# A change to a kernel

A Trainium2 kernel in raw Bass. Each change is traced through the code before it is run; then its result is given, and at the end why.

## The inputs

From the reference program:

~~~python
kernel_name = 'mk_xattn_seq_d4_seqx_r8_c7eb1f'
~~~

The reference program's inputs, by name, type and shape:

~~~text
x: float32 [4, 256, 256]
ctx_2048: float32 [4, 256, 256]
mask_BxS2_ik0: int32 [4, 256]
mask_1x1xSxS2_fc1: float32 [1, 1, 256, 256]
mask_Bx1xSxS2_ff1: float32 [4, 1, 256, 256]
mask_Bx1xSxS2_ff0: float32 [4, 1, 256, 256]
L0_xattn_q_w: float32 [256, 256]
L0_xattn_q_b: float32 [256]
L0_xattn_kv_w: float32 [256, 512]
L0_xattn_kv_b: float32 [512]
L0_xattn_out_w: float32 [256, 256]
L0_xattn_out_b: float32 [256]
L0_xattn_postnorm_w: float32 [256]
L0_xattn_mlp_w1: float32 [256, 1024]
L0_xattn_mlp_b1: float32 [1024]
L0_xattn_mlp_w2: float32 [1024, 256]
L0_xattn_mlp_b2: float32 [256]
L1_xattn_ln1_scale: float32 [256]
L1_xattn_ln1_offset: float32 [256]
L1_xattn_wq1: float32 [256, 2048]
L1_xattn_bq1: float32 [2048]
L1_xattn_wk1: float32 [256, 2048]
L1_xattn_bk1: float32 [2048]
L1_xattn_wv1: float32 [256, 2048]
L1_xattn_bv1: float32 [2048]
L1_xattn_wo1: float32 [2048, 256]
L1_xattn_bo1: float32 [256]
L1_xattn_bias_k1: float32 [1, 1, 16, 128]
L1_xattn_bias_v1: float32 [1, 1, 16, 128]
L1_xattn_ln2_scale: float32 [256]
L1_xattn_ln2_offset: float32 [256]
L1_xattn_wq2: float32 [256, 2048]
L1_xattn_bq2: float32 [2048]
L1_xattn_wk2: float32 [256, 2048]
L1_xattn_bk2: float32 [2048]
L1_xattn_wv2: float32 [256, 2048]
L1_xattn_bv2: float32 [2048]
L1_xattn_wo2: float32 [2048, 256]
L1_xattn_bo2: float32 [256]
L1_xattn_bias_k2: float32 [1, 1, 16, 128]
L1_xattn_bias_v2: float32 [1, 1, 16, 128]
L1_xattn_ln_mlp_scale: float32 [256]
L1_xattn_ln_mlp_offset: float32 [256]
L1_xattn_w_fc1: float32 [256, 1024]
L1_xattn_b_fc1: float32 [1024]
L1_xattn_w_fc2: float32 [1024, 256]
L1_xattn_b_fc2: float32 [256]
L2_xattn_ln1_s: float32 [256]
L2_xattn_ln1_b: float32 [256]
L2_xattn_w_qkv: float32 [256, 768]
L2_xattn_b_qkv: float32 [768]
L2_xattn_w_ao: float32 [256, 256]
L2_xattn_b_ao: float32 [256]
L2_xattn_ln2_s: float32 [256]
L2_xattn_ln2_b: float32 [256]
L2_xattn_w_q: float32 [256, 256]
L2_xattn_b_q: float32 [256]
L2_xattn_w_kv: float32 [256, 512]
L2_xattn_b_kv: float32 [512]
L2_xattn_w_co: float32 [256, 256]
L2_xattn_b_co: float32 [256]
L2_xattn_ln3_s: float32 [256]
L2_xattn_ln3_b: float32 [256]
L2_xattn_w1: float32 [256, 1024]
L2_xattn_b1: float32 [1024]
L2_xattn_w2: float32 [1024, 256]
L2_xattn_b2: float32 [256]
L3_xattn_Wq: float32 [256, 256]
L3_xattn_bq: float32 [256]
L3_xattn_Wk: float32 [256, 64]
L3_xattn_bk: float32 [64]
L3_xattn_Wv: float32 [256, 64]
L3_xattn_bv: float32 [64]
L3_xattn_Wo: float32 [256, 256]
L3_xattn_bo: float32 [256]
L3_xattn_gamma: float32 [256]
L3_xattn_beta: float32 [256]
~~~

## The kernel

This version passes the check below. Parts that the changes do not touch are left out, as marked.

~~~python
from contextlib import ExitStack
import concourse.bass as bass
from concourse import mybir
ALU = mybir.AluOpType
ACT = mybir.ActivationFunctionType
AX = mybir.AxisListType
F32 = mybir.dt.float32
I32 = mybir.dt.int32
P = 128
B = 4
T = 256
D = 256
KT = D // P
QT = T // P
F = 4 * D
FT = F // P
QUAD = 4
# ... lines 18 to 27 left out
KQ_BANK, T_BANK, PV_BANK, V_BANK, Y_BANK = 2, 4, 6, 7, [3, 5]
# ... lines 29 to 40 left out
    def at(self, name, turn, k=0):
        return turn * self.per[name] + (self.base[name] + k)
# ... lines 43 to 47 left out
        self.before, self.norm = before, norm
        self.qcol, self.kcol = "q" + name, "k" + name
class Small:
    def __init__(self, name, parts, kv=KT, res=2, kinds="mult", scale=1.0, turn_lag=4, copy_lag=4,
                 vector_copies=(), host=None):
        self.name, self.parts, self.kv, self.res, self.kinds, self.scale = name, parts, kv, res, kinds, scale
        self.vector_copies, self.turn_lag, self.copy_lag, self.host = vector_copies, turn_lag, copy_lag, host
        self.dh = SLOT // res
# ... lines 56 to 58 left out
        self.units = QUAD * self.vqs
        self.count = len(parts) * self.units
        self.tiles = 2 * len(parts)
        self.ktiles = 2 if res == 2 else 1
        self.vw = 256 if res == 2 else 64
        self.uses = self._bank_uses()
# ... lines 65 to 73 left out
    def y_slot(self, p):
        return self.tile_slot(2 * p + 1) + 4
    def norm_slot(self, p):
        return self.y_slot(p) + 6
    def after(self, slot):
        return slot - 1 if self.kinds == "mult" else slot | (QUAD - 1)
    def invert_slot(self, tile):
        return (tile + 1) * self.units // 2 + (1 if self.kinds == "mult" else 3)
    def last_slot(self):
        return self.norm_slot(len(self.parts) - 1) | (QUAD - 1)
    def loads(self):
        return ["q"] + [f"k{i}" for i in range(2 if self.kv == 4 else 1)] + [f"v{i}" for i in range(self.kv // 2)]
    def projected(self, slot):
        p, s = divmod(slot, self.units)
# ... lines 88 to 94 stand in the diff
        for slot in range(self.last_slot() + 1):
            out += [("n", p) for p in self.normed(slot)]
            out += [("y", p) for p in range(len(self.parts)) if self.y_slot(p) == slot]
            out += self.projected(slot)
        return out
    def use(self, what, p):
        return self.uses.index((what, p))
# ... lines 102 to 115 stand in the diff
        mine = sum(self.by_vector(x) == self.by_vector(u) for x in range(u + 1))
        return ("a_toutv" if self.by_vector(u) else "a_tout"), mine
SMALL = [
    Small("0", [Part("0", b, "v0", "o0", 0, False, None, "l0") for b in range(B)], kv=4, kinds="add", scale=1.0 / 16,
# ... lines 120 to 126 left out
NORMS = dict(
    l0=("rms", 1e-6, "post", None, "v"), l11=("ln", 1e-5, "ln1s", "ln1o", "s"), l12=("ln", 1e-5, "ln2s", "ln2o", "s"),
    l1m=("ln", 1e-5, "lnms", "lnmo", "s"), l21=("ln", 1e-5, "l2s1", "l2b1", "s"),
    l22=("ln", 1e-5, "l2s2", "l2b2", "s"), l23=("ln", 1e-5, "l2s3", "l2b3", "s"), l3t=("raw", 0.0, None, None, "s"),
    l3=("last", 1e-6, None, None, None))
# ... lines 132 to 134 left out
def build(nc, a):
    ctx = ExitStack()
    with ctx:
# ... lines 138 to 140 left out
        def sem(name):
            if name not in sems:
                sems[name] = ctx.enter_context(nc.semaphore(name))
            return sems[name]
        bank = [ctx.enter_context(nc.psum_tensor(f"bank{i}", [P, 512], F32)) for i in range(8)]
        x_rows = sb("x_rows", [P, B * QT, D])
        y_rows = sb("y_rows", [P, B * QT, D])
# ... lines 148 to 151 left out
        marks = {2: sb("marks2", [P, 2]), 4: sb("marks4", [P, 4])}
# ... lines 153 to 159 left out
        g_qkv = [sb("g_qkv", [P, 3, KT, H1 * P])]
# ... lines 161 to 166 left out
        q_res = sb("q_res", [P, 2, 8, T])
# ... lines 168 to 175 left out
        recips = sb("recips", [P, 2, QT, P])
        recip = sb("recip", [P, QT, 16])
# ... lines 178 to 186 left out
        v1 = flat[:, 4 * K1:4 * K1 + 2048].rearrange("p (u t d) -> p u t d", u=2, t=QT)
        pT1 = pT[:, 0:2, :].rearrange("p h (t q) -> p h t q", t=QT)
# ... lines 189 to 194 stand in the diff
        h1T = pT[:, 0:4, :].rearrange("p a (t q) -> p (a t) q", t=2)
        bn = sb("bn", [P, QT, 6])
# ... lines 197 to 199 left out
        def col(name, i):
            return cols[:, COL_AT[name] + i:COL_AT[name] + i + 1]
# ... lines 202 to 213 left out
        def small_stage(c):
            units, tiles, copies = c.count, c.tiles, sum(c.by_vector(u) for u in range(c.count))
# ... lines 216 to 222 stand in the diff
        def norm_stage(name):
            kind, by = NORMS[name][0], NORMS[name][4]
            n = B * (kind != "raw")
            return stage(1, dict(l_bn=n, l_aggr=n, l_ms=B * (kind == "rms"), l_eps=n, l_rstd=n, l_z=n,
                                 l_t=B * (kind != "last"), l_hs=B * (by == "s"), l_hv=B * (by == "v"),
# ... lines 228 to 236 left out
        S = {}
# ... lines 238 to 247 left out
        def end(st, name, turns=1):
            return S[st].base[name] + turns * S[st].per[name]
        def added(eng, st, b):
            eng.wait_ge(sem("r_add"), ADDED.index((st, b)) + 1)
        def rows_turned(eng, name, b):
            s = "l_h" + NORMS[name][4]
            eng.wait_ge(sem(s), S[name].at(s, 0, b + 1))
        block = ctx.enter_context(nc.Block())
        @block.sync
        def _(sp):
            def load(dst, src, name):
                sp.dma_start(dst, src).then_inc(sem(name), 16)
# ... lines 260 to 278 left out
            def group_weights(j, g):
                bs, side = S[f"b1{j}"], g % 2
                before, n = (bs, g - 1) if g >= 2 else (S["b11"], G1 - 1 + g) if j == 2 else (None, 0)
                if before:
                    sp.wait_ge(sem("b_kqp"), before.at("b_kqp", 0, n * HEADS // G1))
                    sp.wait_ge(sem("b_vp"), before.at("b_vp", 0, n * 2 * B))
                load(g_qkv[side][:, :, :, :], a[f"g{j}"][g], f"c_qkv{side}")
                if before:
                    sp.wait_ge(sem("b_v"), before.at("b_v", 0, n * 2 * B))
                load(g_bv[:, side, :], a[f"gbv{j}"][g].to_broadcast([P, H1 * P]), f"c_bv{side}")
                if before:
                    sp.wait_ge(sem("b_yh"), before.at("b_yh", 0, n * HEADS // G1))
                    sp.wait_ge(sem("c_key"), before.at("c_key", 0, n))
# ... lines 292 to 299 left out
            sp.wait_ge(sem("a_scores"), end("a0", "a_scores"))
            group_weights(1, 1)
            sp.wait_ge(sem("m_y"), end("m0", "m_y", B))
# ... lines 303 to 305 left out
            sp.wait_ge(sem("a_yout"), end("a0", "a_yout"))
# ... lines 307 to 309 left out
            a2, a3, n2, n3 = S["a2"], S["a3"], SMALL[1].units, SMALL[2].units
# ... lines 311 to 330 left out
        def _(pe):
            mm = nc.tensor.matmul
            def turn_rows(name, b, out):
                if NORMS[name][0] == "raw":
                    pe.wait_ge(sem("m_out"), S["m2"].at("m_out", b, 1))
                else:
                    pe.wait_ge(sem("l_z"), S[name].at("l_z", 0, b + 1))
                src = x_rows if NORMS[name][0] == "raw" else z
# ... lines 339 to 342 left out
                last.then_inc(sem("l_t"), 1)
            def attention(c):
                st = S["a" + c.name]
                def keys(p, k, t):
                    x = c.parts[p]
                    src = hT if x.self_kv or t >= QT else ctxT
                    return src[:, x.b, k, t % QT * P:(t % QT + 1) * P]
# ... lines 350 to 357 left out
                def project(what, p, n):
# ... lines 359 to 374 left out
                    elif what[0] == "k":
# ... lines 376 to 378 left out
                        src = [ctxT, hT][n] if c.kv == 4 else hT if x.self_kv else ctxT
                        if i < c.ktiles:
# ... lines 381 to 383 left out
                            if i == c.ktiles - 1 and c.kv != 4:
                                last.then_inc(sem("a_proj"), 1)
# ... lines 386 to 389 left out
                    if n == 1 and (what[0] != "k" or c.kv == 4):
                        last.then_inc(sem("a_proj"), 1)
                def scores(first):
# ... lines 393 to 395 left out
                    for part in range(QT // c.halves):
                        for u in range(first, first + QUAD):
# ... lines 398 to 403 left out
                            if part == QT // c.halves - 1:
                                last.then_inc(sem("a_scores"), 1)
# ... lines 406 to 416 left out
                def times_v(vq):
# ... lines 418 to 422 left out
                    if vq % c.vqs == 0:
                        pe.wait_ge(sem("a_pout"), st.at("a_pout", 0, c.evacuated(c.loads()[-1], vq // c.vqs)[1]))
                    if first == 0 and tile > 0:
                        pe.wait_ge(sem("a_oout"), st.at("a_oout", 0, tile))
# ... lines 427 to 438 left out
                def reciprocals(tile):
                    pe.wait_ge(sem("a_recip"), st.at("a_recip", 0, tile + 1))
# ... lines 441 to 443 left out
                    last.then_inc(sem("a_rt"), 1)
                def outputs(p, q):
                    if q == 0:
                        free(c.use("y", p))
                        pe.wait_ge(sem("a_oout"), st.at("a_oout", 0, 2 * p + 2))
# ... lines 449 to 452 left out
                    if q == 1:
                        last.then_inc(sem("a_proj"), 1)
                def slot(s):
                    if s < c.count and s % QUAD == 0:
# ... lines 457 to 468 stand in the diff
                        turn_rows(name, b, bank[7])
                    for vq in range(c.count // QUAD):
# ... lines 471 to 477 left out
                    for p in range(len(c.parts)):
                        for q in range(QT):
                            if c.y_slot(p) + q == s:
                                outputs(p, q)
# ... lines 482 to 492 stand in the diff
                    for f in range(FT + 2):
                        if b == 0 and after:
                            for s in {1: [2, 3], 2: [4, 5, 6], 4: [7, 8, 9, 10, 11],
                                      8: range(12, c.last_slot() - c.count + 1)}.get(f, []):
                                after(c.count + s)
                        elif b == 0 and f == 8:
                            turn_rows(before, B - 1, bank[7])
                        elif b >= 1 and f == NORM_AT:
                            if b == 1:
                                rows_turned(pe, before, B - 1)
# ... lines 503 to 508 stand in the diff
                            pe.wait_ge(sem("m_gelu"), st.since("m_gelu", b, f - 3))
                            if b == 0 and f == 2 and n == 1:
                                pe.wait_ge(sem("b_yout"), end("b12", "b_yout"))
                            if b == 0 and f == 0 and n != 1:
                                pe.wait_ge(sem("a_max"), end("a" + c.name, "a_max"))
# ... lines 514 to 517 left out
                        if f >= 2:
                            if f == 2:
                                pe.wait_ge(sem("m_out"), st.at("m_out", b))
                                if b == 0 and n != 1:
                                    for name in ("a_tout", "a_toutv"):
                                        pe.wait_ge(sem(name), end("a" + c.name, name))
# ... lines 524 to 528 left out
            def wide(j, before, own):
# ... lines 530 to 548 left out
                def values(u, t):
                    g, b = divmod(u, B)
                    if u % B == 0:
                        weights("c_qkv", g, 16)
                    pe.wait_ge(sem("b_v"), st.at("b_v", 0, 2 * u + t))
                    for k in range(KT):
                        last = mm(bank[V_BANK][:, :], ctxT[:, b, k, t * P:(t + 1) * P], g_qkv[g % 2][:, 2, k, :],
                                  start=(k == 0), stop=(k == KT - 1))
                    last.then_inc(sem("b_vp"), 1)
# ... lines 558 to 571 left out
                def times_v(n):
# ... lines 573 to 576 left out
                    pe.wait_ge(sem("b_oout"), st.at("b_oout", 0, n))
# ... lines 578 to 581 left out
                def project(n):
                    u, h = divmod(n, H1)
                    g, b = divmod(u, B)
                    if n % (B * H1) == 0:
                        weights("c_o", g, 32)
                    if h == 0:
                        pe.wait_ge(sem("b_yout"), st.at("b_yout", 0, u))
                    pe.wait_ge(sem("b_oout"), st.at("b_oout", 0, n + 1))
                    with_key = h == H1 - 1 and g == G1 - 1
                    for q in range(QT):
                        last = mm(bank[Y_BANK[q]][:, 0:D], oT1[:, n % H1, q * P:(q + 1) * P], g_o[g % 2][:, h, :],
                                  start=(h == 0), stop=(h == H1 - 1 and not with_key))
                    if with_key:
                        pe.wait_ge(sem("d_tout"), st.at("d_tout", 0, b + 1))
                        pe.wait_ge(sem("c_keyout"), st.at("c_keyout", 0, G1))
                        for q in range(QT):
                            last = mm(bank[Y_BANK[q]][:, 0:D], p_keyT[:, b, q * P:(q + 1) * P], key_out[:, :],
                                      start=False, stop=True)
                    last.then_inc(sem("b_yh"), 1)
# ... lines 601 to 614 left out
                if j == 1:
                    pe.wait_ge(sem("m_gelu"), end("m0", "m_gelu", B))
# ... lines 617 to 624 left out
                if j == 1:
                    pe.wait_ge(sem("m_out"), end("m0", "m_out", B))
                for n in range(HEADS):
# ... lines 628 to 656 left out
                    if h == H1 - 1 and u > UNITS - B:
# ... lines 658 to 661 left out
                        turn_rows(own, u - (UNITS - B) - 1, bank[V_BANK])
                rows_turned(pe, own, B - 2)
                learned_weights(B - 1)
# ... lines 665 to 693 stand in the diff
        def _(act):
            def take_rows(name, b, src):
                kind, eps, scale, offset, by = NORMS[name]
                act.wait_ge(sem("l_t"), S[name].at("l_t", 0, b + 1))
                for k in range(KT):
                    last = nc.scalar.activation(hT[:, b, k, :], src[:, k * T:(k + 1) * T], ACT.Identity,
# ... lines 700 to 714 stand in the diff
                        for i in range(c.ktiles):
# ... lines 716 to 727 stand in the diff
                        last = nc.scalar.activation(s, s, ACT.Exp, bias=negmax[:, u % PROBS, k:k + 1], scale=-1.0,
                                                    accum_out=sums[:, tile % 2, q, j * c.res + r:j * c.res + r + 1])
                    last.then_inc(sem("a_exp"), 1)
                def turned(u):
                    act.wait_ge(sem("a_t"), st.at("a_t", 0, u + 1))
# ... lines 733 to 741 stand in the diff
                    if slot < c.count:
                        exps(slot)
                    ahead = slot - 1 + c.turn_lag - c.copy_lag
                    for p in [p for x in range(ahead if slot else 0, ahead + 1) for p in c.normed(x)]:
                        name, b = (c.host, B - 1) if p < 0 else (c.parts[p].norm, c.parts[p].b)
# ... lines 747 to 755 stand in the diff
                    for f in range(FT):
                        act.wait_ge(sem("m_h"), st.at("m_h", b, f + 1))
                        nc.scalar.activation(h1T[:, f, :], bank[f % 4][:, 0:T], gelu,
                                             bias=col(f"b1{n}", f)).then_inc(sem("m_gelu"), 1)
                        if b >= 1 and f == NORM_AT + 1:
# ... lines 761 to 766 stand in the diff
                def kq(n):
                    u, h = divmod(n, H1)
# ... lines 769 to 772 left out
                    src = bank[KQ_BANK]
# ... lines 774 to 777 left out
                def exps(n):
# ... lines 779 to 781 left out
                    for q in range(QT):
                        last = nc.scalar.activation(probs1[:, n % 2, q, :], bank[q][:, 0:K1], ACT.Exp,
                                                    bias=stats1[:, n % 2, 1, q:q + 1], scale=scale,
# ... lines 785 to 798 left out
                for n in range(HEADS):
# ... lines 800 to 809 left out
                    if h == H1 - 1 and u > UNITS - B:
                        take_rows(own, u - (UNITS - B) - 1, bank[V_BANK])
                learned_weights(B - 1)
            act.wait_ge(sem("s_first"), 80)
            attention(SMALL[0])
# ... lines 815 to 823 stand in the diff
        @block.vector
        def _(dve):
            v = nc.vector
            def row_stats(name, b, src):
# ... lines 828 to 840 left out
                if kind == "rms":
                    v.tensor_tensor(ms[:, at], mv[:, at, 0], mv[:, at, 0], ALU.mult).then_inc(sem("l_ms"), 1)
# ... lines 843 to 847 left out
            def norm_rows(name, b, src):
                kind = NORMS[name][0]
                st = S[name]
                if kind == "raw":
                    return
                if kind == "last":
                    for q in range(b * QT, (b + 1) * QT):
                        last = v.scalar_tensor_tensor(z[:, q, :], src[:, q, :], mv[:, q, 0:1], row("gamma"),
                                                      ALU.subtract, ALU.mult)
                    last.then_inc(sem("l_z"), 1)
                dve.wait_ge(sem("l_rstd"), st.at("l_rstd", 0, b + 1))
                if kind == "last":
                    dve.wait_ge(sem("l_z"), st.at("l_z", 0, b + 1))
                for q in range(b * QT, (b + 1) * QT):
                    if kind == "rms":
                        last = v.tensor_scalar(z[:, q, :], src[:, q, :], rstd[:, q:q + 1], None, ALU.mult)
                    elif kind == "ln":
                        last = v.tensor_scalar(z[:, q, :], src[:, q, :], mv[:, q, 0:1], rstd[:, q:q + 1],
                                               ALU.subtract, ALU.mult)
                    else:
                        last = v.scalar_tensor_tensor(z[:, q, :], z[:, q, :], rstd[:, q:q + 1], row("beta"),
                                                      ALU.mult, ALU.add)
                last.then_inc(sem("l_out" if kind == "last" else "l_z"), 1)
            def take_rows(name, b, src):
                kind, eps, scale, offset, by = NORMS[name]
                dve.wait_ge(sem("l_t"), S[name].at("l_t", 0, b + 1))
# ... lines 874 to 882 stand in the diff
                    if p >= 2:
                        dve.wait_ge(sem("a_scores"), st.at("a_scores", 0, (p - 1) * c.units))
                    src = bank[c.bank_of(m)]
                    for i in range(KT):
                        for r in range(c.res):
                            last = v.tensor_scalar(q_res[:, p % 2, i * c.res + r, :], src[:, i * T:(i + 1) * T],
                                                   col(c.parts[p].qcol, i), marks[c.res][:, r:r + 1], ALU.add, ALU.mult)
                    last.then_inc(sem("a_pout"), 1)
                def values(what, p):
                    m = c.use(what, p)
                    dve.wait_ge(sem("a_proj"), st.at("a_proj", 0, c.proj(what, p)))
                    if p >= 2:
                        dve.wait_ge(sem("a_pv"), st.at("a_pv", 0, (p - 1) * c.vqs))
                    t = 2 * int(what[1])
                    n, d = c.vw // SLOT, c.dh
                    to = v_two if c.res == 2 else v_four
                    src = bank[c.bank_of(m)][:, :].rearrange("p (t w) -> p t w", t=2)[:, :, 0:c.vw]
                    src = src.rearrange("p t (s r d) -> p t s r d", s=n, r=c.res)
                    add = row(c.parts[p].vrow)[:, 0:c.vw].rearrange("p (s r d) -> p s r d", s=n, r=c.res)
                    for r in range(c.res):
                        for x in range(2):
# ... lines 904 to 909 stand in the diff
                def mask_count(p):
                    return max(p - 2, 1) if c.name == "2" else p + 1
                def times_mask(u):
# ... lines 913 to 915 left out
                    dve.wait_ge(sem("a_scores"), st.at("a_scores", 0, u + 1))
                    if u >= PROBS:
                        dve.wait_ge(sem("a_t"), st.at("a_t", 0, u - PROBS + 1))
                    v.tensor_tensor(probs[:, u % PROBS, :], bank[u % QUAD][:, :],
                                    mask_m[:, mask_side(p), :], ALU.mult).then_inc(sem("a_masked"), 1)
                def maxima(u):
# ... lines 922 to 924 left out
                    else:
                        if u % c.units == 0:
                            dve.wait_ge(sem("a_mask"), st.at("a_mask", 0, mask_count(p)))
                        dve.wait_ge(sem("a_scores"), st.at("a_scores", 0, u + 1))
# ... lines 929 to 931 left out
                    src = out if c.kinds == "mult" else bank[u % QUAD][:, :]
# ... lines 933 to 941 left out
                        dve.wait_ge(sem("a_pv"), st.at("a_pv", 0, (u - TURNED) // QUAD + 1))
                    v.tensor_copy(pT[:, u % TURNED, :], bank[4 + u % 2][:, :]).then_inc(sem("a_toutv"), 1)
# ... lines 944 to 950 stand in the diff
                    for q in range(QT):
                        last = v.tensor_copy(recips[:, tile % 2, q, :].rearrange("p (n d) -> p n d", d=c.dh),
                                             recip[:, q, 0:n].rearrange("p (n o) -> p n o", o=1)
                                             .to_broadcast([P, n, c.dh]))
                    last.then_inc(sem("a_recip"), 1)
                def outputs(tile):
                    dve.wait_ge(sem("a_rt"), st.at("a_rt", 0, tile + 1))
                    v.tensor_copy(recipT[:, :], bank[6][:, T:2 * T]).then_inc(sem("a_rout"), 1)
                    if tile >= 4:
                        dve.wait_ge(sem("a_proj"), st.at("a_proj", 0, c.proj("y", tile // 2 - 2)))
                    dve.wait_ge(sem("a_rout"), st.at("a_rout", 0, tile + 1))
                    v.tensor_tensor(oT[:, tile // 2 % 2, tile % 2, :], bank[6][:, 0:T], recipT[:, :], ALU.mult)\
                        .then_inc(sem("a_oout"), 1)
                def add_outputs(p):
                    x = c.parts[p]
                    added(dve, "a" + x.name, x.b)
                    dve.wait_ge(sem("a_proj"), st.at("a_proj", 0, c.proj("y", p)))
                    yb = dst[:, both(x.b), :]
                    v.tensor_tensor(yb, bank[7][:, :].rearrange("p (q d) -> p q d", q=QT), yb, ALU.add)\
                        .then_inc(sem("a_yout"), 1)
# ... lines 971 to 984 stand in the diff
                for slot in range(c.last_slot() + 1):
                    if slot < c.count:
                        maxima(slot)
# ... lines 988 to 993 stand in the diff
                        if c.invert_slot(tile) == slot:
                            invert(tile)
                        if c.after(c.tile_slot(tile)) == slot:
                            outputs(tile)
                    for p, x in enumerate(c.parts):
                        if c.after(c.y_slot(p) + 1) == slot:
                            add_outputs(p)
                        if c.after(c.y_slot(p) + 1) + 2 == slot:
                            norm_rows(x.norm, x.b, dst)
                        if c.after(c.norm_slot(p)) == slot and NORMS[x.norm][4] == "v":
# ... lines 1004 to 1020 stand in the diff
                        xq = x_rows[:, b * QT + q, :]
                        last = v.tensor_tensor(xq, bank[4 + q][:, 0:D], xq, ALU.add)
                    last.then_inc(sem("m_out"), 1)
                    if NORMS[own][0] != "raw":
                        dve.wait_ge(sem("m_out"), st.at("m_out", b, 1))
                        row_stats(own, b, x_rows)
            def wide(j, before, own):
                st = S[f"b1{j}"]
                scale = P ** -0.5
                def values(u, t):
                    g = u // B
                    dve.wait_ge(sem("b_vp"), st.at("b_vp", 0, 2 * u + t + 1))
                    if u % B == 0 and t == 0:
                        dve.wait_ge(sem(f"c_bv{g % 2}"), st.at(f"c_bv{g % 2}", 0, 16 * (g // 2 + 1)))
                    if u >= 2:
                        dve.wait_ge(sem("b_pv"), st.at("b_pv", 0, (u - 1) * H1))
                    src = bank[V_BANK]
                    v.tensor_tensor(v1[:, u % 2, t, :], src[:, :], g_bv[:, g % 2, :], ALU.add).then_inc(sem("b_v"), 1)
                def maxima(n):
# ... lines 1040 to 1044 left out
                    v.tensor_scalar(stats1[:, n % 2, 1, :], stats1[:, n % 2, 0, :], -scale, None,
                                    ALU.mult).then_inc(sem("b_negmax"), 1)
# ... lines 1047 to 1060 left out
                def outputs(n):
# ... lines 1062 to 1064 left out
                    v.tensor_copy(oT1[:, n % H1, :], bank[PV_BANK][:, 0:T]).then_inc(sem("b_oout"), 1)
# ... lines 1066 to 1108 left out
            dve.wait_ge(sem("s_zero"), 1)
            attention(SMALL[0])
# ... lines 1111 to 1120 stand in the diff
            nc.gpsimd.memset(half[:, :], -0.5).then_inc(sem("s_half"), 1)
            pool.wait_ge(sem("s_half"), 1)
            nc.gpsimd.memset(v_two[:, :, :, :, :], 0.0)
            nc.gpsimd.memset(v_four[:, :, :, :, :], 0.0).then_inc(sem("s_zero"), 1)
            def first_mask(b):
                if b >= 2:
                    pool.wait_ge(sem("a_max"), S["a0"].at("a_max", 0, (b - 1) * SMALL[0].units))
                nc.gpsimd.tensor_scalar(mask_a[:, b % 2, 0:T], mask_i[:, b, :], 0.0, BIG, ALU.is_equal, ALU.mult)\
                    .then_inc(sem("a_mask"), 1)
            def additive(c, what, b):
                st, side = S["a" + c.name], 0 if what == "2" else (b + 1) % 2
                if what == "2":
                    pool.wait_ge(sem("s_m2"), 16)
                else:
                    pool.wait_ge(sem(f"a_maskin{side}"), st.at(f"a_maskin{side}", 0, 16 * (b // 2 + 1)))
                to, of = mask_a[:, side, :], mask_m[:, side, :]
                if c.kinds == "mult":
                    ins = nc.gpsimd.tensor_scalar(to, of, -1.0, 10000.0 / c.scale, ALU.add, ALU.mult)
                else:
                    ins = nc.gpsimd.tensor_scalar(to, of, 1.0 / c.scale, 0.0, ALU.mult, ALU.add)
                ins.then_inc(sem("a_mask"), 1)
            def bias(orow, b, dst=x_rows):
                nc.gpsimd.tensor_tensor(dst[:, both(b), :], x_rows[:, both(b), :], row2(orow),
                                        ALU.add).then_inc(sem("r_add"), 1)
            def power(name, b):
                pool.wait_ge(sem("l_eps"), S[name].at("l_eps", 0, b + 1))
                nc.gpsimd.tensor_tensor(rstd[:, both(b)], ms[:, both(b)], half[:, :], ALU.pow).then_inc(sem("l_rstd"), 1)
            def power_and_bias(name, b, orow):
                power(name, b)
                pool.wait_ge(sem("l_z"), S[name].at("l_z", 0, b + 1))
                bias(orow, b)
# ... lines 1152 to 1160 left out
            pool.wait_ge(sem("s_rows"), 16)
# ... lines 1162 to 1168 left out
            for b in range(B):
                power_and_bias("l11", b, "o1")
            for b in range(B):
# ... lines 1172 to 1201 stand in the diff
        return w.reshape(w.shape[0] // P, P, w.shape[1]).transpose(1, 0, 2)
    def turned(x):
        return x.reshape(B, T, KT, P).transpose(0, 3, 2, 1)
# ... lines 1205 to 1241 left out
    for j in (1, 2):
# ... lines 1243 to 1246 left out
        kv = np.zeros((G1, P, H1, heads), np.float32)
# ... lines 1248 to 1253 left out
    cols = dict(q0=L0["q_b"], k0=kvb0[:, 0], b10=L0["mlp_b1"], post=L0["postnorm_w"], ln1s=L1["ln1_scale"],
# ... lines 1255 to 1257 left out
                b12=L2["b1"], q3=bq3, k3=np.concatenate([bk3, bk3]), bq1=L1["bq1"], bk1=L1["bk1"],
# ... lines 1259 to 1278 left out
~~~

## The check

Each version is built for the chip and then run in the instruction-level simulator with its race detector on. The run must end, and the outputs must be finite and agree with the reference within bounds. A version can fail by a data race, a semaphore race, a deadlock, NaN or inf, wrong values, a read of memory that it has not written, or a refusal by the build. The simulator fills memory that was never written with NaN and refuses most reads of bytes that still belong to an earlier tile. The race detector takes semaphore waits and drains, with what follows from them, as order. Queue order serves between TensorE's matmuls and transposes, except in the row-tile case below; on another engine it does not order a compute instruction's write after an earlier compute instruction's read, whatever the distance. It also counts as data races, when nothing orders them, two engines on one PSUM bank and 32-partition quadrant, reads included; two matmuls from different row tiles of one tiling mode into one bank and quadrant; and two Pool instructions in which different Q7 cores both read or both write the same 16 partitions, the cores being counted from each operand's start partition. A wait on an engine's compute instruction covers its earlier compute instructions. Most reads of SBUF or PSUM bytes last written under another tensor's name are refused, padding included.

## Change 1, to the kernel above

~~~diff
--- before.py
+++ after.py
@@ -88,7 +88,7 @@
         at = [3, 6, 13] if self.kinds == "mult" else [2, 6, 14] if len(self.loads()) == 3 else [2, 6, 14, 22, 26]
         return [(n, p + 1) for n, x in zip(self.loads(), at) if x == s and p + 1 < len(self.parts)]
     def normed(self, slot):
-        got = [-1] if slot == 0 and self.host else []
+        got = [-1] if slot == 10 and self.host else []
         return got + [p for p, x in enumerate(self.parts) if x.norm != "l3" and self.norm_slot(p) == slot]
     def _bank_uses(self):
         out = [(n, 0) for n in self.loads()]
@@ -102,14 +102,18 @@
     def proj(self, what, p):
         return sum(w != "n" for w, _ in self.uses[:self.use(what, p) + 1])
     def bank_of(self, m):
-        return [7, 6, 4, 5, 7][m] if m < len(self.loads()) else 7
+        return ([6, 7, 6] if self.host else [7, 6, 4, 5, 7])[m] if m < len(self.loads()) else 7
     def before(self, m):
         same = [x for x in range(m) if self.bank_of(x) == self.bank_of(m)]
         return self.uses[same[-1]] if same else None
     def evacuated(self, what, p):
-        by_scalar = what[0] == "k"
-        mine = sum(w != "n" and (w[0] == "k") == by_scalar for w, _ in self.uses[:self.use(what, p) + 1])
+        by_scalar = self.by_scalar(what, p)
+        mine = sum(w != "n" and self.by_scalar(w, x) == by_scalar for w, x in self.uses[:self.use(what, p) + 1])
         return ("a_kout" if by_scalar else "a_pout"), mine
+    def by_scalar(self, what, p):
+        return what[0] == "k" or self.spread(what, p)
+    def spread(self, what, p):
+        return what == "q" and p >= 1 and self.host is not None
     def by_vector(self, u):
         return u % 8 in self.vector_copies
     def copied(self, u):
@@ -189,6 +193,8 @@
         p_keyT = pT[0:G1 * H1, 2:4, :].rearrange("p a (h q) -> p (a h) q", h=2)
         oT1 = pT[:, 8:10, :].rearrange("p a (h q) -> p (a h) q", h=2)
         qT1 = pT[:, 10, :].rearrange("p (h q) -> p h q", h=2)
+        q_all = g_qkv[0][:, :, :, :].rearrange("p w k d -> p (w k d)")[:, 0:2 * KT * T]
+        q_all = q_all.rearrange("p (x i t) -> p x i t", x=2, i=KT)
         stats1 = sb("stats1", [P, 2, 4, QT])
         p_key = sb("p_key", [P, B * QT, G1 * H1])
         key_out = sb("key_out", [G1 * H1, D])
@@ -216,7 +222,9 @@
             uses = [w for w, _ in c.uses if w != "n"]
             return stage(1, dict(
                 a_maskin0=0 if c.name == "0" else 32, a_maskin1=0 if c.name == "0" else 32, a_mask=5 if c.name == "2" else B,
-                a_proj=len(uses), a_kout=sum(w[0] == "k" for w in uses), a_pout=sum(w[0] != "k" for w in uses), a_scores=units,
+                a_proj=len(uses), a_kout=sum(w != "n" and c.by_scalar(w, p) for w, p in c.uses),
+                a_pout=sum(w != "n" and not c.by_scalar(w, p) for w, p in c.uses), a_scores=units,
+                a_spread=len(c.parts) - 1 if c.host else 0,
                 a_masked=units if c.kinds == "mult" else 0, a_max=units, a_exp=units, a_t=units,
                 a_tout=units - copies, a_toutv=copies, a_pv=units // QUAD, a_inv=tiles, a_recip=tiles, a_rt=tiles,
                 a_rout=tiles, a_oout=tiles, a_yout=len(c.parts)))
@@ -457,12 +465,17 @@
                         if s % c.units == 0:
                             p, n = s // c.units, [w for w in c.loads() if w[0] == "k"][-1]
                             pe.wait_ge(sem("a_kout"), st.at("a_kout", 0, c.evacuated(n, p)[1]))
-                            pe.wait_ge(sem("a_pout"), st.at("a_pout", 0, c.evacuated("q", p)[1]))
+                            if c.spread("q", p):
+                                pe.wait_ge(sem("a_spread"), st.at("a_spread", 0, p))
+                            else:
+                                pe.wait_ge(sem("a_pout"), st.at("a_pout", 0, c.evacuated("q", p)[1]))
                         scores(s)
                     if s == c.turn_lag:
                         pe.wait_ge(sem("a_pout"), st.at("a_pout", 0, c.evacuated(c.loads()[-1], 0)[1]))
                         if c.name == "0":
                             pe.wait_ge(sem("s_const"), 64)
+                        else:
+                            pe.wait_ge(sem("m_out"), end("m1" if c.name == "2" else "m2", "m_out", B))
                     for p in c.normed(s):
                         free(c.use("n", p))
                         name, b = (c.host, B - 1) if p < 0 else (c.parts[p].norm, c.parts[p].b)
@@ -482,11 +495,12 @@
                     for n in range(2):
                         for what, p in c.projected(s - n) if s >= n else []:
                             project(what, p, n)
-                for what in c.loads():
-                    project(what, 0, 0)
-                    project(what, 0, 1)
-                return slot
-            def mlp(n, before, own, after=None, c=None):
+                if c.name == "0":
+                    for what in c.loads():
+                        project(what, 0, 0)
+                        project(what, 0, 1)
+                return slot, project
+            def mlp(n, before, own, after=None, c=None, project=None):
                 st = S[f"m{n}"]
                 pe.wait_ge(sem("s_wm"), 32 * (n + 1))
                 for b in range(B):
@@ -503,6 +517,23 @@
                             else:
                                 rows_turned(pe, own, b - 2)
                             turn_rows(own, b - 1, bank[7])
+                        if b == B - 1 and project:
+                            if f == 1:
+                                if n == 1:
+                                    pe.wait_ge(sem("b_oout"), end("b12", "b_oout"))
+                                else:
+                                    pe.wait_ge(sem("a_oout"), end("a2", "a_oout"))
+                                project("q", 0, 0)
+                            elif f == 2:
+                                project("q", 0, 1)
+                            elif f == 7:
+                                rows_turned(pe, own, b - 1)
+                                project("k0", 0, 0)
+                            elif f == 8:
+                                project("k0", 0, 1)
+                                project("v0", 0, 0)
+                            elif f == 9:
+                                project("v0", 0, 1)
                         if f < FT:
                             if f == 0:
                                 rows_turned(pe, before, b)
@@ -665,29 +696,26 @@
                 project(HEADS - 1)
             pe.wait_ge(sem("s_first"), 80)
             c = SMALL[0]
-            slot = attention(c)
+            slot, _ = attention(c)
             for s in range(c.count + 2):
                 slot(s)
             mlp(0, "l0", "l11", slot, c)
             wide(1, "l11", "l12")
             wide(2, "l12", "l1m")
             pe.wait_ge(sem("d_tout"), end("b12", "d_tout"))
-            mlp(1, "l1m", "l21")
             pe.wait_ge(sem("s_w1"), 32)
-            rows_turned(pe, "l21", B - 2)
+            c = SMALL[1]
+            slot, project = attention(c)
+            mlp(1, "l1m", "l21", project=project)
             pe.wait_ge(sem("m_gelu"), end("m1", "m_gelu", B))
-            pe.wait_ge(sem("m_out"), end("m1", "m_out", B))
-            c = SMALL[1]
-            slot = attention(c)
             for s in range(c.count + 2):
                 slot(s)
-            mlp(2, "l23", "l3t", slot, c)
+            last, after = c, slot
             pe.wait_ge(sem("s_w1"), 64)
-            rows_turned(pe, "l3t", B - 2)
+            c = SMALL[2]
+            slot, project = attention(c)
+            mlp(2, "l23", "l3t", after, last, project)
             pe.wait_ge(sem("m_gelu"), end("m2", "m_gelu", B))
-            pe.wait_ge(sem("m_out"), end("m2", "m_out", B))
-            c = SMALL[2]
-            slot = attention(c)
             for s in range(c.last_slot() + 1):
                 slot(s)
         @block.scalar
@@ -700,15 +728,21 @@
                                                 bias=col(offset, k) if offset else 0.0,
                                                 scale=col(scale, k) if scale else 1.0)
                 last.then_inc(sem("l_hs"), 1)
-            def attention(c):
+            def keys_of(c):
                 st = S["a" + c.name]
                 def keys(what, p):
                     m = c.use(what, p)
                     act.wait_ge(sem("a_proj"), st.at("a_proj", 0, c.proj(what, p)))
-                    if p >= 2:
+                    if what == "q" and p >= 3:
+                        act.wait_ge(sem("a_spread"), st.at("a_spread", 0, p - 2))
+                    elif p >= 2:
                         act.wait_ge(sem("a_scores"), st.at("a_scores", 0, (p - 1) * c.units))
                     src, bias = bank[c.bank_of(m)], c.parts[p].kcol
-                    if c.kv == 4:
+                    if what == "q":
+                        for i in range(KT):
+                            last = nc.scalar.activation(q_all[:, p % 2, i, :], src[:, i * T:(i + 1) * T], ACT.Identity,
+                                                        bias=col(c.parts[p].qcol, i))
+                    elif c.kv == 4:
                         i = int(what[1])
                         last = nc.scalar.activation(kT[:, p % 2, i, :], src[:, :], ACT.Identity, bias=col(bias, i))
                     else:
@@ -716,12 +750,15 @@
                             last = nc.scalar.activation(kT[:, p % 2, i, 0:T], src[:, i * T:(i + 1) * T], ACT.Identity,
                                                         bias=col(bias, i))
                     last.then_inc(sem("a_kout"), 1)
+                return keys
+            def attention(c):
+                st, keys = S["a" + c.name], keys_of(c)
                 def exps(u):
                     p, i, half, r, j = c.unit(u)
                     tile = 2 * p + i
                     act.wait_ge(sem("a_max"), st.at("a_max", 0, u + 1))
                     if tile >= 2 and u % (c.units // 2) == 0:
-                        act.wait_ge(sem("a_recip"), st.at("a_recip", 0, tile - 1))
+                        act.wait_ge(sem("a_inv"), st.at("a_inv", 0, tile - 1))
                     for q in ([half] if c.halves == 2 else range(QT)):
                         s = probs[:, u % PROBS, :] if c.halves == 2 else probs[:, u % PROBS, q * T:(q + 1) * T]
                         k = 0 if c.halves == 2 else q
@@ -733,9 +770,10 @@
                     if u >= TURNED:
                         act.wait_ge(sem("a_pv"), st.at("a_pv", 0, (u - TURNED) // QUAD + 1))
                     nc.scalar.activation(pT[:, u % TURNED, :], bank[4 + u % 2][:, :], ACT.Copy).then_inc(sem("a_tout"), 1)
-                for what in c.loads():
-                    if what[0] == "k":
-                        keys(what, 0)
+                if c.name == "0":
+                    for what in c.loads():
+                        if what[0] == "k":
+                            keys(what, 0)
                 for slot in range(c.count + c.copy_lag):
                     if slot >= c.copy_lag and not c.by_vector(slot - c.copy_lag):
                         turned(slot - c.copy_lag)
@@ -747,9 +785,9 @@
                         if NORMS[name][4] == "s":
                             take_rows(name, b, bank[7])
                     for what, p in c.projected(ahead) if ahead >= 0 else []:
-                        if what[0] == "k":
+                        if c.by_scalar(what, p):
                             keys(what, p)
-            def mlp(n, gelu, before, own):
+            def mlp(n, gelu, before, own, keys=None):
                 st = S[f"m{n}"]
                 for b in range(B):
                     act.wait_ge(sem("m_y"), st.at("m_y", b))
@@ -761,6 +799,8 @@
                             take_rows(own, b - 1, bank[7])
                     if b == 0 and NORMS[before][4] == "s":
                         take_rows(before, B - 1, bank[7])
+                    if b == B - 1 and keys:
+                        keys("k0", 0)
             def wide(j, before, own):
                 st = S[f"b1{j}"]
                 scale = P ** -0.5
@@ -815,9 +855,9 @@
             mlp(0, ACT.Gelu_apprx_tanh, "l0", "l11")
             wide(1, "l11", "l12")
             wide(2, "l12", "l1m")
-            mlp(1, ACT.Gelu, "l1m", "l21")
+            mlp(1, ACT.Gelu, "l1m", "l21", keys_of(SMALL[1]))
             attention(SMALL[1])
-            mlp(2, ACT.Gelu_apprx_tanh, "l23", "l3t")
+            mlp(2, ACT.Gelu_apprx_tanh, "l23", "l3t", keys_of(SMALL[2]))
             attention(SMALL[2])
         def plain_wait(dve):
             dve.sem_inc(sem("e_step"), 1)
@@ -874,9 +914,8 @@
                 for k in range(KT):
                     last = v.tensor_scalar(hT[:, b, k, :], src[:, k * T:(k + 1) * T], col(scale, k), None, ALU.mult)
                 last.then_inc(sem("l_hv"), 1)
-            def attention(c):
+            def projections_of(c):
                 st = S["a" + c.name]
-                dst = y_rows if c.name == "0" else x_rows
                 def queries(p):
                     m, b = c.use("q", p), c.parts[p].b
                     dve.wait_ge(sem("a_proj"), st.at("a_proj", 0, c.proj("q", p)))
@@ -904,6 +943,11 @@
                             out = to[:, p % 2, t + x, r, :].rearrange("p (s r d) -> p s r d", s=n, r=c.res)
                             last = v.tensor_tensor(out[:, :, r, :], src[:, x, :, r, :], add[:, :, r, :], ALU.add)
                     last.then_inc(sem("a_pout"), 1)
+                return queries, values
+            def attention(c):
+                st = S["a" + c.name]
+                queries, values = projections_of(c)
+                dst = y_rows if c.name == "0" else x_rows
                 def mask_side(p):
                     x = c.parts[p]
                     return 0 if x.name == "2" else x.b % 2 if x.name == "0" else (x.b + 1) % 2
@@ -944,7 +988,11 @@
                 def invert(tile):
                     n = 4 * c.res
                     dve.wait_ge(sem("a_exp"), st.at("a_exp", 0, (tile + 1) * c.units // 2))
+                    if c.host and tile >= 1:
+                        dve.wait_ge(sem("a_recip"), st.at("a_recip", 0, tile))
                     v.reciprocal(recip[:, :, 0:n], sums[:, tile % 2, :, 0:n]).then_inc(sem("a_inv"), 1)
+                    if c.host:
+                        return
                     dve.wait_ge(sem("a_inv"), st.at("a_inv", 0, tile + 1))
                     if tile >= 2:
                         dve.wait_ge(sem("a_rt"), st.at("a_rt", 0, tile - 1))
@@ -971,14 +1019,12 @@
                     dve.wait_ge(sem("a_yout"), st.at("a_yout", 0, p + 1))
                     dve.sem_inc(sem("a_pout"), 1)
                     row_stats(x.norm, x.b, dst)
-                queries(0)
-                if c.host:
-                    norm_rows(c.host, B - 1, x_rows)
                 if c.name == "0":
+                    queries(0)
                     dve.wait_ge(sem("s_const"), 64)
-                for what in c.loads():
-                    if what[0] == "v":
-                        values(what, 0)
+                    for what in c.loads():
+                        if what[0] == "v":
+                            values(what, 0)
                 if c.kinds == "mult":
                     for u in range(QUAD):
                         times_mask(u)
@@ -988,6 +1034,8 @@
                         if c.kinds == "mult" and slot % QUAD == 3 and slot + 1 < c.count:
                             for u in range(slot + 1, slot + 1 + QUAD):
                                 times_mask(u)
+                    if slot == 3 and c.host:
+                        norm_rows(c.host, B - 1, x_rows)
                     if 0 <= slot - c.copy_lag < c.count and c.by_vector(slot - c.copy_lag):
                         turned(slot - c.copy_lag)
                     for tile in range(c.tiles):
@@ -1004,17 +1052,20 @@
                             take_rows(x.norm, x.b, bank[7])
                     for s in range(max(slot - 4, 0), slot + 1):
                         for what, p in c.projected(s):
-                            if c.after(s + 1) == slot and what == "q":
+                            if c.after(s + 1) == slot and what == "q" and not c.spread(what, p):
                                 queries(p)
                             elif c.after(s + 1) == slot and what[0] == "v":
                                 values(what, p)
-            def mlp(n, before, own):
+            def mlp(n, before, own, queries=None, values=None):
                 st = S[f"m{n}"]
                 if n == 1:
                     norm_rows(before, B - 1, x_rows)
                 for b in range(B):
                     if b >= 1:
                         norm_rows(own, b - 1, x_rows)
+                    if b == B - 1 and queries:
+                        queries(0)
+                        values("v0", 0)
                     added(dve, f"m{n}", b)
                     dve.wait_ge(sem("m_y"), st.at("m_y", b, 1))
                     for q in range(QT):
@@ -1111,10 +1162,10 @@
             mlp(0, "l0", "l11")
             wide(1, "l11", "l12")
             wide(2, "l12", "l1m")
-            mlp(1, "l1m", "l21")
+            dve.wait_ge(sem("s_rows"), 16)
+            mlp(1, "l1m", "l21", *projections_of(SMALL[1]))
             attention(SMALL[1])
-            mlp(2, "l23", "l3t")
-            dve.wait_ge(sem("s_rows"), 16)
+            mlp(2, "l23", "l3t", *projections_of(SMALL[2]))
             attention(SMALL[2])
         @block.gpsimd
         def _(pool):
@@ -1172,30 +1223,74 @@
                 power_and_bias("l12", b, "o2")
             for b in range(B):
                 power_and_bias("l1m", b, "m1")
+            def attention(c, after):
+                st = S["a" + c.name]
+                def residues(p):
+                    m = c.evacuated("q", p)[1]
+                    pool.wait_ge(sem("a_kout"), st.at("a_kout", 0, m))
+                    if p >= 2:
+                        pool.wait_ge(sem("a_scores"), st.at("a_scores", 0, (p - 1) * c.units))
+                    to = q_res[:, p % 2, 0:KT * c.res, :].rearrange("p (i r) t -> p i r t", i=KT)
+                    for r in range(c.res):
+                        last = nc.gpsimd.tensor_scalar(to[:, :, r, :], q_all[:, p % 2, :, :], marks[c.res][:, r:r + 1],
+                                                       None, ALU.mult)
+                    last.then_inc(sem("a_spread"), 1)
+                def widen(tile):
+                    n = 4 * c.res
+                    pool.wait_ge(sem("a_inv"), st.at("a_inv", 0, tile + 1))
+                    if tile >= 2:
+                        pool.wait_ge(sem("a_rt"), st.at("a_rt", 0, tile - 1))
+                    for q in range(QT):
+                        last = nc.gpsimd.tensor_copy(recips[:, tile % 2, q, :].rearrange("p (n d) -> p n d", d=c.dh),
+                                                     recip[:, q, 0:n].rearrange("p (n o) -> p n o", o=1)
+                                                     .to_broadcast([P, n, c.dh]))
+                    last.then_inc(sem("a_recip"), 1)
+                for slot in range(c.last_slot() + 1):
+                    for tile in range(c.tiles):
+                        if c.invert_slot(tile) == slot:
+                            widen(tile)
+                    for what, p in c.projected(slot - 1) if slot >= 1 else []:
+                        if what == "q":
+                            residues(p)
+                    after(slot)
+            def after2(slot):
+                c = SMALL[1]
+                if slot == 12:
+                    pool.wait_ge(sem("l_z"), S["l21"].at("l_z", 0, B))
+                    bias("o2s", B - 1)
+                    additive(c, "2c", 0)
+                for b, x in enumerate([4 * c.units, 5 * c.units, 6 * c.units]):
+                    if slot == x + 5:
+                        additive(c, "2c", b + 1)
+                for b, x in enumerate([7 * c.units, 8 * c.units]):
+                    if slot == x + 5:
+                        additive(SMALL[2], "3", b)
+                for p, x in enumerate(c.parts):
+                    if slot == c.after(c.y_slot(p) + 1):
+                        power(x.norm, x.b)
+                    if slot == c.after(c.y_slot(p) + 1) + 3:
+                        pool.wait_ge(sem("l_z"), S[x.norm].at("l_z", 0, x.b + 1))
+                        bias("o2c" if x.norm == "l22" else "m2", x.b)
+            def after3(slot):
+                c = SMALL[2]
+                if slot == 12:
+                    pool.wait_ge(sem("l_t"), S["l3t"].at("l_t", 0, B))
+                    bias("o3", B - 1)
+                for b in (2, 3):
+                    if slot == (b - 1) * c.units + 5:
+                        additive(c, "3", b)
+                for p, x in enumerate(c.parts):
+                    if slot == c.after(c.y_slot(p) + 1):
+                        power(x.norm, x.b)
             additive(SMALL[1], "2", 0)
-            for b in range(B):
+            for b in range(B - 1):
                 power_and_bias("l21", b, "o2s")
-            additive(SMALL[1], "2c", 0)
-            for b in range(B):
-                if b == B - 1:
-                    additive(SMALL[1], "2c", 1)
-                power_and_bias("l22", b, "o2c")
-            additive(SMALL[1], "2c", 2)
-            power_and_bias("l23", 0, "m2")
-            additive(SMALL[1], "2c", 3)
-            for b in range(1, B):
-                power_and_bias("l23", b, "m2")
-            for b in range(B):
-                if b == B - 1:
-                    additive(SMALL[2], "3", 0)
-                    additive(SMALL[2], "3", 1)
+            power("l21", B - 1)
+            attention(SMALL[1], after2)
+            for b in range(B - 1):
                 pool.wait_ge(sem("l_t"), S["l3t"].at("l_t", 0, b + 1))
                 bias("o3", b)
-            additive(SMALL[2], "3", 2)
-            power("l3", 0)
-            additive(SMALL[2], "3", 3)
-            for b in range(1, B):
-                power("l3", b)
+            attention(SMALL[2], after3)
 def _layouts(i):
     import numpy as np
     def tiles(w):
~~~

### Trace

1. The hunks, in order.
   - `normed`: the host row turn moves from slot 0 to slot 10.
   - `bank_of`: first loads of a host stage use banks [6, 7, 6]. `evacuated`, `by_scalar` and `spread` move "q" with p >= 1 to ScalarE.
   - `q_all`: a view of `g_qkv[0]`.
   - Stage counts: `a_kout` and `a_pout` change, `a_spread` is new.
   - PE slot: waits on `a_spread` and on `m_out`. PE `mlp`: projects q, k0, v0 in its last b. The `s_w1` waits move ahead of the mlps.
   - ScalarE: `keys` handles q; `exps` waits on `a_inv`; k0 is taken in `mlp`.
   - VectorE: `queries(0)` and `values` run in `mlp`; `invert` loses the widening; the host norm is at slot 3; the `s_rows` wait moves earlier.
   - Pool: `residues`, `widen`, and masks, powers and biases by slot.

2. Bank uses in a host stage. The loads are q, k0, v0 on 6, 7, 6; everything later is on 7. With the "mult" list the projections run at slots 3–4, 6–7 and 13–14 (add: 2–3, 6–7, 14–15), so the turn at 10 falls between k0 and v0. `_bank_uses` calls the same `normed`, so `use` and the PE agree. ScalarE takes the rows when `ahead` is 10, after the k0 copy on its own queue. No order is inverted.

3. Counts. For eight parts `a_spread` is 7, and `residues` runs for p = 1..7. `a_kout` gains seven q's and `a_pout` loses the same seven. `evacuated` counts with the same `by_scalar` predicate. ScalarE emits q and k0 in `uses` order, VectorE y and v0. They match.

4. Is bank 6 free during `mlp`? Hidden matmuls use `bank[f % 4]`, outputs 4 and 5, turns 7. Before q, the PE waits for `b_oout` end (n = 1) or `a_oout` end (n = 2), the last reads of bank 6. v0 reuses bank 6 after q, through `free`, whose body is not printed but rests on `before` and `evacuated`. The first `times_v` waits for v0's `a_pout`.

5. Bank 7 in the last b. At f == 7, `rows_turned(pe, own, b - 1)` precedes k0. Could it hang? ScalarE turns those rows after gelu `NORM_AT + 1`, and at f == 7 the PE has issued hidden tiles 0..6. That needs `NORM_AT` at most 5. The constant is not printed.

6. A full trip at b = 3. VectorE does `norm_rows(own, 2)`, then `queries(0)` (PE f = 1, 2), then `values` (PE f = 8, 9), then waits `m_y`. The PE's `m_out` wait at f == 2 concerns the previous b, already issued. At f == 8, v0 needs only q's `a_pout`. ScalarE's `keys("k0", 0)` follows its gelus. The cycle does not close.

7. Reuse across stages. `q_res[:, 0]`, `v_*` and `kT[:, 0]` are rewritten with no scores wait for p < 2. The writers wait on `a_proj` of a matmul issued after every earlier score and PV matmul. The check lets a wait cover the engine's earlier instructions, and the Trainium skill says matmuls complete in program order. Ordered.

8. `q_all`. It needs 2*2*256 = 1024 elements. `g_qkv[0]` holds 3*2*512 = 3072, `values` filling a 512-wide bank from it. Same tensor name, and the last wide reads are PE matmuls before the projection ScalarE waits for. For p >= 3, `a_spread` p - 2 frees the side: p = 3 waits for `residues(1)`. In the next stage p = 1 reuses the side read by p = 7, but the PE waited `a_spread` 7 before those scores, so `a_proj` carries it.

9. `residues`: two or four Pool `tensor_scalar` calls, SBUF only, out [P, 2, T] and in [P, 2, T], rows i*res + r as `queries` has them. The sum-then-mark arithmetic is unchanged. All start at partition 0, so each Q7 core keeps its own partitions, as the Trainium skill describes. p >= 2 waits for `a_scores` of the part before last.

10. `recip` and `recips`. `invert` at tile t waits `a_recip` t, so Pool has read tile t - 1. `widen` waits `a_inv` t + 1 and, from tile 2, `a_rt` t - 1. `sums` is read only by `reciprocal`, so `exps` waiting on `a_inv` is sufficient. For tile 0 of a stage, VectorE has already waited on `a_rt` of the previous stage's last tile, and the PE had `a_recip` before it.

11. Does Pool overwrite a live mask? `additive(c, "2c", 1)` writes side 0 at slot 4u + 5, after `widen(7)` at 4u + 1 (or 4u + 3). That follows `a_inv` 8, hence all exps and maxima of parts 0–3. The same offset holds at 5u, 6u, 7u, 8u, and in `after3` at u and 2u. Part 5's maxima at slot 5u find the mask written at 4u + 5. The mask DMA waits are not printed.

12. Order of `r_add`. The o2s biases run b = 0, 1, 2, then 3 at slot 12, before part 0's y; o2c and m2 follow by part, then o3. This is the removed sequence. At slot 12, `l_z` of l21 comes from VectorE's slot 3, whose `l_rstd` is the `power` issued before `attention`. For l3t, `l_t` comes from PE slot 10. VectorE's norm at +2 needs the power at +0, Pool's bias at +3 needs that norm. No ring.

13. Transposes into banks 4 and 5 start at `turn_lag`, behind the new `m_out` wait. Scores in 0–3 remain behind `m_gelu` end. The earlier `s_rows` wait cannot stall, as Pool already waits for it before the l11 biases.

14. `s_w1` 64 is now awaited before `mlp(2)`, while slots from `c.count + 2` of stage 2, among them the last y projection, run inside it. If the second weight load waits for that y, both stop. The deciding sync lines, 311 to 330, are left out, so this stays open.

15. Every printed access closes. The riskiest new one is ScalarE's write of `q_all`, closed by `a_spread` and `a_proj`. The forecast is a pass; the main doubt is a hang on the moved `s_w1` wait, then on `NORM_AT`.

Verdict before the run: it passes the check (chance of passing: 62 in 100).

### Result

The version passed the check.

## Why change 1 passed

A near version deadlocked:

~~~text
DeadlockException: Deadlock detected!
simulate(): machine quiescent with 68 timeline(s) still parked — deadlock:
  core 0 I-11378: parked on SemWait { wait: SyncWait { sync_type: semaphore, id: 127, ant_name: Some("a_max"), wait_mode: sem_ge_imm, wait_value: Some(137), wait_reg: None }, receive_overhead_ns: 8 }
  core 0 I-155: parked on SemWait { wait: SyncWait { sync_type: semaphore, id: 127, ant_name: Some("a_max"), wait_mode: sem_ge_imm, wait_value: Some(192), wait_reg: None }, receive_overhead_ns: 0 }
[cut]
~~~

From that version to this one:

~~~diff
--- before.py
+++ after.py
@@ -1032,9 +1032,9 @@
                     if slot < c.count:
                         maxima(slot)
-                    if slot == 3 and c.host:
-                        norm_rows(c.host, B - 1, x_rows)
                         if c.kinds == "mult" and slot % QUAD == 3 and slot + 1 < c.count:
                             for u in range(slot + 1, slot + 1 + QUAD):
                                 times_mask(u)
+                    if slot == 3 and c.host:
+                        norm_rows(c.host, B - 1, x_rows)
                     if 0 <= slot - c.copy_lag < c.count and c.by_vector(slot - c.copy_lag):
                         turned(slot - c.copy_lag)
~~~

The place that most easily breaks is VectorE's slot loop in `attention`, where `norm_rows(c.host, B - 1, x_rows)` was inserted. Here it stands after the block with `if c.kinds == "mult" and slot % QUAD == 3 and slot + 1 < c.count:`, so that block still runs at slots 3, 7, 11 and onward.

In the near version the line `if slot == 3 and c.host:` came above that block and took it in. `times_mask` then covered only u = 0..3 before the loop and u = 4..7 at slot 3. Nothing multiplied unit 8, so `maxima(8)` likely stayed on a wait for its masked scores; those lines of `maxima` are left out.

The message fits. `exps(u)` waits `a_max` for u + 1; if the first stage contributes 128, the parked value 137 is unit 8 (128 + 9). The other, 192, would then be 64 units into the same stage and short of its end: the 13 in the "mult" list `at` needs at least 14 units in a part, and the stage has eight parts. The base and the parked engines are not printed, so the pairing is likely, not stated.

The rule is from the code: a semaphore wait needs the increments its count names, and by indentation the deeper block belongs to the `if` above it.

Of the other new waits, these close in the printed lines: `a_spread` for `q_all`, `a_inv` and `a_recip` for `recip`.

The trace in hindsight. The forecast was right. 

Steps 6, 8 and 10 carry it: the last b of `mlp`, `q_all`, and the `recip` handover, and their counts hold on recounting. The trace never followed the `times_mask` block beside the moved norm, though the near version deadlocked there; step 12 takes the norm at slot 3 without its neighbours.

Steps 5 and 14 rested on left-out lines (`NORM_AT`, sync lines 311 to 330), step 4 on the body of `free`, and step 11 on the mask loads. The pass settles that neither the moved `s_w1` wait nor `NORM_AT` hangs in the simulator. It says nothing about the chip.

To carry over. When a change inserts an `if` into a slot loop, check which block the following deeper lines now belong to, and count the semaphore increments over the whole loop against the last wait.
